# A change to a kernel

A Trainium2 kernel in raw Bass. Each change is traced through the code before it is run; then its result is given, and at the end why.

## The inputs

From the reference program:

~~~python
kernel_name = 'mk_audio_tower_d1_tok_audfeat256_r4_e2b839'
~~~

The reference program's inputs, by name, type and shape:

~~~text
x: float32 [64, 1, 10240]
L0_tok_conv0_w: float32 [128, 1, 10]
L0_tok_conv0_b: float32 [128]
L0_tok_conv1_w: float32 [128, 128, 8]
L0_tok_conv1_b: float32 [128]
L0_tok_conv2_w: float32 [128, 128, 4]
L0_tok_conv2_b: float32 [128]
L0_tok_conv3_w: float32 [128, 128, 4]
L0_tok_conv3_b: float32 [128]
L0_tok_n0_w: float32 [128]
L0_tok_n0_b: float32 [128]
L0_tok_n1_w: float32 [128]
L0_tok_n1_b: float32 [128]
L0_tok_n2_w: float32 [128]
L0_tok_n2_b: float32 [128]
L0_tok_n3_w: float32 [128]
L0_tok_n3_b: float32 [128]
L0_tok_n4_w: float32 [128]
L0_tok_n4_b: float32 [128]
L0_tok_mlp_w1: float32 [128, 512]
L0_tok_mlp_b1: float32 [512]
L0_tok_mlp_w2: float32 [512, 512]
L0_tok_mlp_b2: float32 [512]
L0_tok_mlp_w3: float32 [512, 1]
L0_tok_mlp_b3: float32 [1]
L0_attn_Wq: float32 [64, 64]
L0_attn_bq: float32 [64]
L0_attn_Wk: float32 [64, 64]
L0_attn_bk: float32 [64]
L0_attn_Wv: float32 [64, 64]
L0_attn_bv: float32 [64]
L0_ffn_route_id: int32 [64]
L0_ffn_Wi: float32 [128, 64]
L0_ffn_bi: float32 [128]
L0_ffn_Wr: float32 [2, 16, 128, 128]
L0_ffn_br: float32 [2, 16, 128]
L0_ffn_Ws: float32 [2, 1, 128, 128]
L0_ffn_bs: float32 [2, 1, 128]
L0_ffn_Wo: float32 [64, 128]
L0_ffn_bo: float32 [64]
~~~

## The kernel

This version passes the check below. Parts that the changes do not touch are left out, as marked.

~~~python
from contextlib import ExitStack
import concourse.bass as bass
from concourse import mybir
F32 = mybir.dt.float32
F32R = mybir.dt.float32r
BF16 = mybir.dt.bfloat16
I32 = mybir.dt.int32
ALU = mybir.AluOpType
ACT = mybir.ActivationFunctionType
AX = mybir.AxisListType
P = 128
B = 64
L = 10240
EPS = 1e-5
TEMP = 1e-5
T0, T1, T2, T3 = 2048, 512, 256, 128
K0, STR0 = 10, 5
LPAD = L + 6
GS = 4
NG = B // GS
HALF = T0 // 2
XW = STR0 * (HALF - 1) + K0 + 0
NTAP = K0 + 1
# ... lines 24 to 34 left out
EW = P + 1
D = 64
CB, CG, CN = 0, 3, 6
CG4, CN4, CM1, CM2, CW3, CBQ, CBK, CBI = 9, 10, 11, 15, 19, 23, 24, 25
NCOLS = 26
FAR = 1e30
W = 4
# ... lines 42 to 53 left out
FULL = conv_tiles(LOOP_FROM)
FULLN = norm_tiles(LOOP_FROM)
def before(g, tiles, full_from):
# ... lines 57 to 67 left out
def waits_behind(eng, sem, count, *others):
    others = [(s, c if isinstance(c, int) else eng.compute_val(c)) for s, c in others]
    eng.wait_ge(sem, count)
    for s, c in others:
        until(eng, s, c)
def each_iteration(eng, step, before_last=None):
# ... lines 74 to 82 left out
CHUNKS = 4
CH = HALF // CHUNKS
# ... lines 85 to 103 left out
def has(g, what):
    if not isinstance(g, int):
        return True
    return {"conv1": g < NG, "conv2": 0 <= g - 1 < NG, "conv3": 0 <= g - 2 < NG, "next": g + 1 < NG,
            "batch": 0 <= g - 1 and g <= LAST}[what]
def tiles_of(g, tiles, full):
    return tiles(g) if isinstance(g, int) else full
def audio_kernel(nc, a, out):
    with ExitStack() as ctx:
        F = ctx.enter_context(nc.sbuf_tensor("F", [P, B * T3], F32))
# ... lines 114 to 126 stand in the diff
    with ExitStack() as ctx:
        def sb(name, shape, dt=F32, at=None):
            return (at or ctx).enter_context(nc.sbuf_tensor(name, shape, dt))
        def sem(name):
            return outer.enter_context(nc.semaphore(name))
        convs = ctx.enter_context(ExitStack())
# ... lines 133 to 158 left out
            S = sb("S", [P, SR, 3, CH], BF16, st)
# ... lines 160 to 168 left out
        with ExitStack() as cv:
# ... lines 170 to 176 left out
            N = sb("N", [P, NRING, T1], F32, cv)
            AF = sb("AF", [P, NRING, T1], F32, cv)
        scratch = nc.dram_tensor("scratch", (ROWS, B * T0), BF16, kind="Internal").ap()
# ... lines 180 to 190 left out
        turned = sem("turned")
# ... lines 192 to 233 left out
        block = ctx.enter_context(nc.Block())
        @block.sync
        def _(sp):
            sp.dma_start(wraw[:, :, :], a["wconv"]).then_inc(w_in, 16)
            x = a["xpad"]
            halves = bass.AP(x.tensor, x.offset, [(LPAD, B), (STR0 * HALF, 2), (1, XW)])
            sp.dma_start(xs[:, :], halves).then_inc(x_in, 16)
            sp.wait_ge(tg_clear, 1)
            sp.wait_ge(gram_act, 1)
            for t in range(0, BLK, 2):
                sp.dma_start(TG[STR0 * t:STR0 * t + K0, t, :], Gs[0:K0, :]).then_inc(tg_in, 16)
            bias_row = Gs[K0:K0 + 1, :].unsqueeze(1).broadcast_to([1, BLK, NTAP])
            sp.dma_start(TG[BW:BW + 1, :, :], bias_row).then_inc(tg_in, 16)
            sp.wait_ge(ones_set, 2)
            for i in range(3 * NTAP, ROWS):
                sp.dma_start(scratch[i, :].rearrange("(p t) -> p t", p=P), ones_bf[:, :]).then_inc(ones_out, 16)
            for m in range(CHUNKS * NTAP):
                c, k = divmod(m, NTAP)
                sp.wait_ge(low_ready, m + 1)
                dst = scratch[k:3 * NTAP:NTAP, :].rearrange("i (p c t) -> c p i t", p=P, c=CHUNKS)[c]
                sp.dma_start(dst, S[:, m % SR, :, :]).then_inc(rows_out[m % SR], 16)
            sp.wait_ge(ones_out, 16 * (ROWS - 3 * NTAP))
            for i in range(SR):
                sp.wait_ge(rows_out[i], 16 * len(range(i, CHUNKS * NTAP, SR)))
            def load(clip, slot):
                for q in range(3):
                    src = scratch[:, bass.ds(clip * T0, T0)]
                    sp.dma_start(R[ROWS * q:ROWS * (q + 1), slot, :], src).then_inc(r_in[slot], 16)
            for s in range(4):
                load(s, s)
            with sp.Fori(0, NG - 1) as i:
                for s in range(4):
                    sp.wait_ge(conv0_done, i * 16 + (4 * s + 4))
                    load(i * 4 + (4 + s), s)
            sp.wait_ge(conv0_done, B * 4)
            for dst, name in ((raw1, "mlp1"), (raw2, "mlp2")):
                sp.dma_start(dst, a[name]).then_inc(mlp_in, 16)
        @block.gpsimd
        def _(pool):
            pool.wait_ge(x_in, 16)
            W = STEP_T * STR0
            def stage(i):
                for d in range(2):
                    waits_behind(pool, x_in, 16, (turned, i * 2 + (d - 1)))
                    nc.gpsimd.tensor_copy(xst[:, d, 0:W + 5], xs[:, bass.ds(i * (2 * W) + d * W, W + 5)]).then_inc(staged, 1)
# ... lines 279 to 284 left out
            def borders0(clip, slot):
                waits_behind(pool, x_in, 16, (h0_low, clip * 4 + 4), (conv1_done, clip - 1))
# ... lines 287 to 290 left out
            def square(g, par, n, tile):
# ... lines 292 to 296 left out
                nc.gpsimd.tensor_tensor(sqf[:, :], y, y, ALU.mult).then_inc(sq_done, 1)
# ... lines 298 to 311 left out
            def step(g, par):
                tiles = tiles_of(g, conv_tiles, FULL)
                norms = tiles_of(g, norm_tiles, FULLN)
                if has(g, "conv1"):
                    for s in range(3):
                        borders0(g * 4 + (s + 1), (s + 1) % 2)
                        square(g, par, s, tiles[s])
                first = 3 if has(g, "conv1") else 0
                squares = [lambda n=n: square(g, par, n, tiles[n]) for n in range(first, len(tiles))]
                edges = [lambda n=n: borders(g, n, norms[n]) for n in range(len(norms))]
                for f in edges[:2]:
                    f()
                if has(g, "conv1"):
                    order = edges[2:4] + squares[:1] + edges[4:]
                    if has(g, "next"):
                        order += [lambda: borders0(g * 4 + 4, 0)]
                    order += squares[1:]
                else:
                    order = edges[2:] + squares
                for work in order:
                    work()
            each_iteration(pool, step)
        @block.scalar
        def _(act):
# ... lines 336 to 355 left out
            def roots(c):
                act.wait_ge(inv_ready, c + 1)
                part = slice(c * CH, (c + 1) * CH)
# ... lines 359 to 371 left out
            def centre(g, par, n, tile):
# ... lines 373 to 375 left out
                src = CONV[bank_of(tile)]
# ... lines 377 to 380 left out
                bias = bc[:, level - 1:level]
# ... lines 382 to 384 left out
            def relu(g, par, n, tile):
# ... lines 386 to 389 left out
                src = N[:, slot, :]
                if level == 3:
                    dst = F[:, bass.ds((g - 3) * (GS * T3), GS * T3)]
                elif level == 1:
                    src = src.rearrange("p (q r) -> p r q", r=2)
                    dst = AF[:, slot, :].rearrange("p (r q) -> p r q", r=2)
                else:
                    src = src.rearrange("p (s q r) -> p r s q", r=2, s=2)
                    dst = AF[:, slot, :].rearrange("p (r s q) -> p r s q", r=2, s=2)
                if level != 3:
                    until(act, al_done, splits_before(g) + max(n - NRING + 1, 0))
                nc.scalar.activation(dst, src, ACT.Relu, scale=cols[:, CG + level - 1:CG + level],
                                     bias=cols[:, CN + level - 1:CN + level]).then_inc(relu_done, 1)
# ... lines 403 to 405 left out
            def step(g, par):
                tiles = tiles_of(g, conv_tiles, FULL)
                norms = tiles_of(g, norm_tiles, FULLN)
                conv1 = has(g, "conv1")
                if conv1:
                    for s in range(2):
                        for r in range(4):
                            relu0(g * 4 + (s + 1), (s + 1) % 2, r)
                        centre(g, par, s, tiles[s])
                if has(g, "batch"):
                    act.wait_ge(iv_done, g * 4)
                    until(act, parts_done, g * 5 - 8)
                    nc.scalar.activation(rs[:, :], iv[:, :], ACT.Sqrt).then_inc(rs_done, 1)
                if conv1:
                    for r in range(4):
                        relu0(g * 4 + 3, 1, r)
                    centre(g, par, 2, tiles[2])
                relus = [lambda n=n: relu(g, par, n, norms[n]) for n in range(len(norms))]
                centres = [lambda n=n: centre(g, par, n, tiles[n]) for n in range(3 if conv1 else 0, len(tiles))]
                ahead = [lambda r=r: relu0(g * 4 + 4, 0, r) for r in range(4)] if conv1 and has(g, "next") else []
                if conv1:
                    order = relus[:4] + centres[:1] + ahead[:1] + relus[4:5] + ahead[1:2] + relus[5:6] + centres[1:2] \
                        + relus[6:] + ahead[2:] + centres[2:]
                else:
                    order = relus + centres
                for work in order:
                    work()
            each_iteration(act, step)
        @block.vector
        def _(dve):
# ... lines 436 to 495 left out
            def inverse(c):
                part = slice(c * CH, (c + 1) * CH)
# ... lines 498 to 524 left out
            def split(g, par, n, tile):
# ... lines 526 to 531 left out
                if level == 1:
                    src = AF[:, slot, :].rearrange("p (r q) -> p r q", r=2)
                    hi, lo = (A1[:, part, :, s, 1:T2 + 1] for part in range(2))
                    until(dve, conv2_done, (g - 1) * 2)
                else:
                    src = AF[:, slot, :].rearrange("p (r s q) -> p r s q", r=2, s=2)
# ... lines 538 to 544 left out
            def step(g, par):
# ... lines 546 to 601 left out
        def _(pe):
            pe.wait_ge(c0_in, 16)
            pe.wait_ge(ones_set, 1)
            nc.tensor.matmul(bank[4][:, 0:NTAP], onesC[:, :], c0[:, :], start=True, stop=True).then_inc(gram_steps, 1)
            pe.wait_ge(gram_steps, 2)
            nc.tensor.matmul(bank[5][0:NTAP, 0:NTAP], c0c[:, :], c0c[:, :], start=True, stop=True).then_inc(gram_steps, 1)
# ... lines 608 to 611 left out
            def turn(i, d):
                waits_behind(pe, const_in, 80, (staged, i * 2 + (d + 1)), (xt0_ready, i * 2 + (d - 1)))
# ... lines 614 to 616 left out
                mm.then_inc(turned, 1)
# ... lines 618 to 660 left out
            def conv_small(g, level, s, fill):
# ... lines 662 to 664 left out
                first, buf, w = (8, A1, T2) if level == 2 else (12, A2, T3)
                dst = CONV[bank_of(tile)]
# ... lines 667 to 705 left out
            def step(g, par):
# ... lines 707 to 756 left out
            each_iteration(pe, step)
MLP_ORDER = ((2, 0), (1, 0), (1, 1), (2, 1), (1, 2), (1, 3), (2, 2), (2, 3))
PASSES = ((0, 0), (0, 1), (1, 0))
def mlp_order(i):
    return [t for t in MLP_ORDER if t[0] == 2 or not isinstance(i, int) or i + 1 < NG]
def mlp_before(i):
    return i * 8 + KC
def mlp_steps(eng, step):
    step(0, 0)
    step(1, 1)
    with eng.Fori(1, NG // 2 - 1) as i:
        for d in range(2):
# ... lines 769 to 775 stand in the diff
        def sb(name, shape, dt=F32):
            return ctx.enter_context(nc.sbuf_tensor(name, shape, dt))
        def sem(name):
            return outer.enter_context(nc.semaphore(name))
# ... lines 780 to 784 left out
        Lrow = sb("Lrow", [2, B * T3])
        mlp_setup = sem("mlp_setup")
        f_high = sem("f_high")
        f_low = sem("f_low")
        z_sums = sem("z_sums")
        z_gelu = sem("z_gelu")
        z_high = sem("z_high")
# ... lines 792 to 805 stand in the diff
                act.wait_ge(z_sums, n + 1)
                until(act, z_low, n - 3)
                b = CM1 + m if layer == 1 else CM2 + m
                nc.scalar.activation(Z[:, at, :], bank[at][:, :], ACT.Gelu, bias=cols[:, b:b + 1]).then_inc(z_gelu, 1)
            def logits(i, par):
                act.wait_ge(logit_sums, i * KC + KC)
                nc.scalar.activation(Lrow[:, bass.ds(i * DM, DM)], bank[4 + par][0:2, :], ACT.Copy).then_inc(logit_rows, 1)
            for m in range(KC):
                gelu(m, m, 1, m)
# ... lines 815 to 820 stand in the diff
            logits(NG - 1, (NG - 1) % 2)
        @block.vector
        def _(dve):
            def split_f(i, par):
                nc.vector.tensor_copy(Fp[:, par, 0, :], F[:, bass.ds(i * DM, DM)]).then_inc(f_high, 1)
                dve.wait_ge(f_high, i + 1)
                nc.vector.tensor_tensor(Fp[:, par, 1, :], F[:, bass.ds(i * DM, DM)], Fp[:, par, 0, :].bitcast(F32),
                                        ALU.subtract).then_inc(f_low, 1)
            def split_z(n, at, hi, lo):
# ... lines 830 to 832 left out
                nc.vector.tensor_tensor(lo, Z[:, at, :], hi.bitcast(F32), ALU.subtract).then_inc(z_low, 1)
# ... lines 834 to 836 left out
            nc.vector.tensor_tensor(W2[:, 1], raw2, W2[:, 0].bitcast(F32), ALU.subtract).then_inc(mlp_setup, 1)
# ... lines 838 to 840 left out
            def step(i, par):
                for j, (layer, m) in enumerate(mlp_order(i)):
                    n = mlp_before(i) + j
                    if layer == 1:
                        split_z(n, j % KC, Z1[:, 1 - par, 0, m, :], Z1[:, 1 - par, 1, m, :])
# ... lines 846 to 851 stand in the diff
        @block.tensor
        def _(pe):
            def chunk(n, at, layer, m, par):
                until(pe, z_gelu, n - 3)
                k = 0
                depth = 1 if layer == 1 else KC
                for kc in range(depth):
                    for w, x in PASSES:
# ... lines 860 to 863 left out
                        mm = nc.tensor.matmul(bank[at][:, :], lhs, rhs, start=(k == 0), stop=(k == 3 * depth - 1))
# ... lines 865 to 878 left out
            def step(i, par):
                order = mlp_order(i)
                for j, (layer, m) in enumerate(order):
                    n = mlp_before(i) + j
                    if j == 0:
                        pe.wait_ge(z_low, KC if isinstance(i, int) and i == 0 else i * 8 + 2)
                    if (layer, m) == (1, 0):
                        pe.wait_ge(f_low, i + 2)
                    chunk(n, j % KC, layer, m, par if layer == 2 else 1 - par)
                    if j == 0 and not (isinstance(i, int) and i == 0):
# ... lines 889 to 906 stand in the diff
        wi = sb("wi", [P, P])
# ... lines 908 to 925 stand in the diff
        sd = sb("sd", [P, W, 3, 3, GS])
        Xn = sb("Xn", [P, W, 2, P])
        H0 = sb("H0", [P, W, GS, D])
        Xc = sb("Xc", [P, W, 2, GS, D])
        Xa = sb("Xa", [P, W, 2, GS, D])
# ... lines 931 to 935 left out
        psum_ = sb("prob_sums", [P, W, 2, GS])
        PT = sb("PT", [P, W, GS, P])
        H1 = sb("H1", [P, W, GS, D])
        H1b = sb("H1b", [P, W, GS, D])
# ... lines 940 to 954 stand in the diff
        stats = [sem(f"stats{i}") for i in range(3)]
        moments = [sem(f"moments{i}") for i in range(3)]
        var_eps = [sem(f"var_eps{i}") for i in range(3)]
        root = [sem(f"root{i}") for i in range(3)]
# ... lines 959 to 978 left out
        h1_ready = sem("h1_ready")
# ... lines 980 to 982 left out
        experts_in = [sem(f"experts_in{h}") for h in range(W)]
        out_done = sem("out_done")
        o_ready = sem("o_ready")
        stored = [sem(f"stored{h}") for h in range(W)]
# ... lines 987 to 993 stand in the diff
        def each_round(eng, steps, behind_first=None):
            one = rounds(steps)
            one(0, ("attention",))
            if behind_first:
                behind_first()
            with eng.Fori(1, ROUNDS) as k:
                one(k, ("attention", "experts"))
            one(ROUNDS, ("experts",))
        def att(h):
            return bank[h]
        def exp(h):
            return bank[W + h]
# ... lines 1006 to 1013 stand in the diff
                sp.dma_start(dst, a[name]).then_inc(tail_in, 16)
            sp.wait_ge(experts_sum, 3)
            def fetch(k, h):
                sp.wait_ge(hidden_ready[2], k * W + (h + 1))
                for c in range(GS):
                    e = sp.value_load(route[0:1, bass.ds(k * (W * GS) + (h * GS + c), 1)], min_val=0, max_val=NE - 1)
                    for l in range(2):
                        sp.dma_start(GW[:, h, c, l, :], wx[:, l, bass.ds(e, 1), :].rearrange("p o w -> p (o w)"))\
                            .then_inc(experts_in[h], 16)
            with sp.Fori(0, NG // W) as k:
                for h in range(W):
                    fetch(k, h)
                for h in range(W):
                    sp.wait_ge(o_ready, k * W + (h + 1))
                    dst = out[bass.ds(k * (W * GS) + h * GS, GS)].rearrange("b c d -> c b d")
                    sp.dma_start(dst, O[:, h]).then_inc(stored[h], 16)
            for h in range(W):
# ... lines 1031 to 1078 stand in the diff
                    .then_inc(ft_ready, 1)
            def root_of(norm, n):
                def f(q, h):
                    act.wait_ge(var_eps[norm], q + 1)
                    nc.scalar.activation(sd[:, h, norm, 1, 0:n], sd[:, h, norm, 0, 0:n], ACT.Sqrt).then_inc(root[norm], 1)
                return f
            def first(q, h):
                act.wait_ge(norm_turned[0], q + 1)
                nc.scalar.activation(H0[:, h].rearrange("p b n -> p (b n)"), att(h)[:, 0:GS * D], ACT.Relu,
                                     scale=cols[:, CG4:CG4 + 1], bias=cols[:, CN4:CN4 + 1]).then_inc(h0_ready, 1)
            def turned(i):
                def f(q, h):
                    act.wait_ge(norm_turned[1 + i], q + 1)
                    nc.scalar.activation(XT[:, h, i].rearrange("p a c -> p (a c)"), (att, exp)[i](h)[:, 0:2 * P], ACT.Copy)\
                        .then_inc(xt_ready[i], 1)
                return f
            def queries_keys(q, h):
                act.wait_ge(qk_done, q + 1)
                for i, b in ((0, CBQ), (1, CBK)):
                    nc.scalar.activation(QK[:, h, i].rearrange("p a c -> p (a c)"), att(h)[:, i * 2 * P:(i + 1) * 2 * P],
                                         ACT.Identity, bias=cols[:, b:b + 1]).then_inc(qk_ready, 1)
            def probs(q, h):
                act.wait_ge(shift_ready, q + 1)
                for c in range(GS):
                    nc.scalar.activation(PR[:, h, c, :], att(h)[:, c * P:(c + 1) * P], ACT.Exp, scale=D ** -0.5,
                                         bias=mx[:, h, 1, c:c + 1], accum_out=psum_[:, h, 0, c:c + 1])\
# ... lines 1105 to 1109 left out
            def hidden0(q, h):
                act.wait_ge(hidden_done[0], q + 1)
                nc.scalar.activation(HF[:, h, 0].rearrange("p b c -> p (b c)"), exp(h)[:, :], ACT.Relu,
                                     bias=cols[:, CBI:CBI + 1]).then_inc(hidden_ready[0], 1)
            def hidden(l):
                def f(q, h):
                    act.wait_ge(hidden_done[1 + l], q + 1)
                    for c in range(GS):
                        clip = (c % 2) * 2 + c // 2
                        ins = nc.scalar.activation(HF[:, h, 1 + l, c, :], exp(h)[:, c * P:(c + 1) * P], ACT.Relu,
                                                   bias=GW[:, h, clip, l, P:EW])
# ... lines 1121 to 1143 stand in the diff
                    for j in range(n):
                        nc.vector.bn_stats(st[:, h, norm, j, :], src(h, j)).then_inc(stats[norm], 1)
                def aggr(q, h):
                    waits_behind(dve, tail_in, 128, (stats[norm], q * n + n))
                    for j in range(n):
                        nc.vector.bn_aggr(mv[:, h, norm, j, :], st[:, h, norm, j, :]).then_inc(moments[norm], 1)
                def eps(q, h):
                    dve.wait_ge(moments[norm], q * n + n)
                    nc.vector.tensor_scalar(sd[:, h, norm, 0, 0:n], mv[:, h, norm, 0:n, 1], unbias, EPS, ALU.mult, ALU.add)\
                        .then_inc(var_eps[norm], 1)
                def inv(q, h):
                    dve.wait_ge(root[norm], q + 1)
                    nc.vector.reciprocal(sd[:, h, norm, 2, 0:n], sd[:, h, norm, 1, 0:n]).then_inc(invroot[norm], 1)
                return [stat, aggr, eps, inv]
            def norm_pooled(q, h):
                dve.wait_ge(invroot[0], q + 1)
                for j in range(2):
                    nc.vector.tensor_scalar(Xn[:, h, j, :], att(h)[:, j * P:(j + 1) * P], mv[:, h, 0, j, 0:1],
                                            sd[:, h, 0, 2, j:j + 1], ALU.subtract, ALU.mult).then_inc(normed[0], 1)
            def layer_norm(i, src):
                def centre(q, h):
                    nc.vector.tensor_tensor(Xc[:, h, i], src(h), mv[:, h, 1 + i, :, 0:1].broadcast_to([P, GS, D]),
                                            ALU.subtract).then_inc(centred[i], 1)
# ... lines 1167 to 1173 left out
            def values(q, h):
                dve.wait_ge(qkv_done, q + 1)
                nc.vector.tensor_tensor(Vt[:, h], att(h)[:, 0:2 * P].rearrange("p (a c) -> p a c", a=2),
                                        bv[:, :].unsqueeze(1).broadcast_to([P, 2, P]), ALU.add).then_inc(v_ready, 1)
# ... lines 1178 to 1181 left out
            def shift(q, h):
                dve.wait_ge(max_done, q + 1)
                nc.vector.tensor_scalar(mx[:, h, 1, :], mx[:, h, 0, :], -D ** -0.5, None, ALU.mult).then_inc(shift_ready, 1)
            def inv_sums(q, h):
                dve.wait_ge(probs_ready, q * GS + GS)
                nc.vector.reciprocal(psum_[:, h, 1, :], psum_[:, h, 0, :]).then_inc(inv_sum, 1)
            def residual(q, h):
# ... lines 1189 to 1193 left out
                ins.then_inc(h1_ready, 1)
            def with_bias(q, h):
                dve.wait_ge(h1_ready, q + (1 + W))
                nc.vector.tensor_tensor(H1b[:, h], H1[:, h], bo[:, :].unsqueeze(1).broadcast_to([P, GS, D]), ALU.add)\
                    .then_inc(h1b_ready, 1)
            def outputs(q, h):
# ... lines 1200 to 1202 left out
                nc.vector.tensor_tensor(O[:, h].rearrange("p b d -> p (b d)"), exp(h)[:, 0:GS * D],
                                        H1b[:, h].rearrange("p b d -> p (b d)"), ALU.add).then_inc(o_ready, 1)
            def sum_experts():
                dve.wait_ge(tail_in, 128)
                for l in range(2):
                    nc.vector.tensor_tensor(wx[:, l], wx[:, l], wsh[:, l, :].unsqueeze(1).broadcast_to([P, NE, EW]), ALU.add)\
# ... lines 1209 to 1211 left out
                nc.vector.tensor_tensor(mats, mats, ident[:, :].unsqueeze(1).broadcast_to([P, 2 * NE, P]), ALU.add)\
                    .then_inc(experts_sum, 1)
            n0 = moments_of(0, 2, lambda h, j: att(h)[:, j * P:(j + 1) * P], pooled, P / (P - 1))
            n1 = moments_of(1, GS, lambda h, j: H0[:, h, j, :], h0_ready, 1.0)
            n2 = moments_of(2, GS, lambda h, j: H1[:, h, j, :], h1_ready, 1.0)
# ... lines 1217 to 1232 stand in the diff
                for c in range(GS):
                    mm = nc.tensor.transpose(att(h)[:, c * P:(c + 1) * P], Fs[:, h, c, :], ident[:, :])
                mm.then_inc(f_turned, 1)
            def pool_time(q, h):
                pe.wait_ge(ft_ready, q + 1)
                pe.wait_ge(wm_ready, q + 1)
                for c in range(GS):
                    pair, one = divmod(c, 2)
                    mm = nc.tensor.matmul(att(h)[one * D:(one + 1) * D, pair * P:(pair + 1) * P], WM[:, h, c, :],
                                          FT[:, h, c, :], start=True, stop=True)
                mm.then_inc(pooled, 1)
            def turn_pooled(q, h):
# ... lines 1245 to 1248 left out
            def turn_normed(i):
                def f(q, h):
                    pe.wait_ge(normed[1 + i], q + 1)
                    for j in range(2):
                        src = Xa[:, h, i, 2 * j:2 * j + 2, :].rearrange("p b d -> p (b d)")
                        mm = nc.tensor.transpose((att, exp)[i](h)[:, j * P:(j + 1) * P], src, ident[:, :])
                    mm.then_inc(norm_turned[1 + i], 1)
                return f
# ... lines 1257 to 1269 left out
            def scores(one):
                def f(q, h):
                    if one == 0:
                        pe.wait_ge(v_ready, q + 1)
                    else:
                        pe.wait_ge(half_scores, q + 1)
                    r = slice(one * D, (one + 1) * D)
                    for pair in range(2):
                        c = 2 * pair + one
                        mm = nc.tensor.matmul(att(h)[:, c * P:(c + 1) * P], QK[r, h, 0, pair, :], QK[r, h, 1, pair, :],
                                              start=True, stop=True)
                    mm.then_inc((half_scores, scores_done)[one], 1)
                return f
            def turn_probs(q, h):
# ... lines 1284 to 1287 left out
            def attend(q, h):
# ... lines 1289 to 1295 left out
            def hidden0(one):
                def f(q, h):
                    if one == 0:
                        pe.wait_ge(xt_ready[1], q + 1)
                    else:
                        pe.wait_ge(half_hidden, q + 1)
                    r = slice(one * D, (one + 1) * D)
                    nc.tensor.matmul(exp(h)[:, one * 2 * P:(one + 1) * 2 * P], wi[r, :],
                                     XT[r, h, 1].rearrange("p a c -> p (a c)"), start=True, stop=True)\
                        .then_inc((half_hidden, hidden_done[0])[one], 1)
                return f
            def hidden(l):
                def f(q, h):
                    pe.wait_ge(hidden_ready[l], q + 1)
                    if l == 0:
                        fetched(q, h)
                    for c in range(GS):
                        clip = (c % 2) * 2 + c // 2
                        mm = nc.tensor.matmul(exp(h)[:, c * P:(c + 1) * P], GW[:, h, clip, l, 0:P],
                                              HF[:, h, l, c, :], start=True, stop=True)
                    mm.then_inc(hidden_done[1 + l], 1)
                return f
            def outputs(q, h):
                pe.wait_ge(hidden_ready[2], q + (1 + W))
                for c in range(GS):
                    clip = (c % 2) * 2 + c // 2
                    mm = nc.tensor.matmul(exp(h)[:, clip * D:(clip + 1) * D], HF[:, h, 2, c, :], wo[:, :], start=True,
                                          stop=True)
                mm.then_inc(out_done, 1)
# ... lines 1325 to 1333 stand in the diff
def bank_of(tile):
    return 2 if tile[0] == 3 else tile[1] % 2
def left_before(g, n):
    bank = bank_of(tiles_of(g, conv_tiles, FULL)[n])
    for back in range(4):
        tiles = FULL if not isinstance(g, int) else conv_tiles(g - back) if g >= back else []
        for m in reversed(range(n if back == 0 else len(tiles))):
            if bank_of(tiles[m]) == bank:
                return convs_before(g - back) + (m + 1)
    return 0
def late(g):
    return [t for t in tiles_of(g, conv_tiles, FULL) if t[0] != 1] if not isinstance(g, int) or g >= 0 else []
# ... lines 1346 to 1355 left out
def patches(xs, i, d):
    w = STEP_T * STR0
    first = xs[:, bass.ds(i * (2 * w) + d * w, w + STR0)]
    return bass.AP(first.tensor, first.offset, [(XW, P), (STR0, STEP_T), (1, K0)])
def kernel(**x):
# ... lines 1361 to 1367 left out
    rows = np.zeros((K0ROWS, 2, P), f)
    kind = np.zeros((K0ROWS, 4), f)
    for q in range(3):
        for part in range(3):
# ... lines 1372 to 1382 left out
    two = lambda v: np.concatenate([v, v])
# ... lines 1384 to 1397 left out
    arrays.update({
        "mlp1": x["tok_mlp_w1"], "mlp2": x["tok_mlp_w2"].reshape(KC, P, DM).transpose(1, 0, 2),
        "b3": np.repeat(x["tok_mlp_b3"][:, None], B, 0),
        "iota": np.tile(np.append(np.arange(D), FAR).astype(f), (P, 1)),
# ... lines 1402 to 1415 left out
~~~

## The check

Each version is built for the chip and then run in the instruction-level simulator with its race detector on. The run must end, and the outputs must be finite and agree with the reference within bounds. A version can fail by a data race, a semaphore race, a deadlock, NaN or inf, wrong values, a read of memory that it has not written, or a refusal by the build. The simulator fills memory that was never written with NaN and refuses most reads of bytes that still belong to an earlier tile. The race detector takes semaphore waits and drains, with what follows from them, as order. Queue order serves between TensorE's matmuls and transposes, except in the row-tile case below; on another engine it does not order a compute instruction's write after an earlier compute instruction's read, whatever the distance. It also counts as data races, when nothing orders them, two engines on one PSUM bank and 32-partition quadrant, reads included; two matmuls from different row tiles of one tiling mode into one bank and quadrant; and two Pool instructions in which different Q7 cores both read or both write the same 16 partitions, the cores being counted from each operand's start partition. A wait on an engine's compute instruction covers its earlier compute instructions. Most reads of SBUF or PSUM bytes last written under another tensor's name are refused, padding included.

## Change 1, to the kernel above

~~~diff
--- before.py
+++ after.py
@@ -114,13 +114,20 @@
         cols = ctx.enter_context(nc.sbuf_tensor("cols", [P, NCOLS], F32))
         ident = ctx.enter_context(nc.sbuf_tensor("ident", [P, P], F32))
         LG = ctx.enter_context(nc.sbuf_tensor("LG", [B, 2, T3], F32))
+        b3 = ctx.enter_context(nc.sbuf_tensor("b3", [B, 1], F32))
+        iota = ctx.enter_context(nc.sbuf_tensor("iota", [P, D + 1], F32))
+        csT = ctx.enter_context(nc.sbuf_tensor("csT", [P, B, 2], F32))
+        WM = ctx.enter_context(nc.sbuf_tensor("WM", [P, W, GS, D], F32))
+        wm_ready = ctx.enter_context(nc.semaphore("wm_ready"))
+        halves = [Half(nc, ctx, i) for i in range(2)]
+        shared = (LG, b3, iota, csT, WM, wm_ready, halves)
         bank = [ctx.enter_context(nc.psum_tensor(f"bank{i}", [P, 512], F32)) for i in range(8)]
         with ExitStack() as mlp:
             weights = [mlp.enter_context(nc.sbuf_tensor(*x)) for x in
                        (("R", [P, 4, T0], BF16), ("W1", [P, 2, DM], F32R), ("W3", [P, KC, P], F32R))]
             convolutions(nc, a, ctx, bank, F, cols, ident, weights)
-            importance_mlp(nc, ctx, bank, F, cols, LG, weights)
-        pool_attend_experts(nc, a, ctx, bank, F, cols, ident, LG, out)
+            importance_mlp(nc, a, ctx, bank, F, cols, ident, shared, weights)
+        pool_attend_experts(nc, a, ctx, bank, F, cols, ident, shared, out)
 def convolutions(nc, a, outer, bank, F, cols, ident, mlp_weights):
     R, W1, W3 = mlp_weights
     raw1, raw2 = raw_weights(R)
@@ -769,7 +776,70 @@
             step(i * 2 + d, d)
     step(NG - 2, 0)
     step(NG - 1, 1)
-def importance_mlp(nc, outer, bank, F, cols, LG, weights):
+class Half:
+    def __init__(self, nc, ctx, i):
+        self.rows = slice(i * B // 2, (i + 1) * B // 2)
+        self.logits_in, self.steps, self.turned, self.ready = (
+            ctx.enter_context(nc.semaphore(f"{name}{i}")) for name in ("logits_in", "imp_steps", "cs_turned", "csT_ready"))
+def importance_buffers(sb, i):
+    return [sb(f"{name}{i}", [B, width]) for name, width in
+            (("imp", T3), ("impn", T3), ("isum", 2), ("ones", T3), ("cs", T3 + 1))]
+def importance_add(nc, dve, half, buffers, LG):
+    imp, impn, isum, ones, cs = buffers
+    r = half.rows
+    nc.vector.memset(ones[r, :], 1.0).then_inc(half.steps, 1)
+    nc.vector.memset(cs[r, 0:1], 0.0).then_inc(half.steps, 1)
+    dve.wait_ge(half.logits_in, 32)
+    nc.vector.tensor_tensor(impn[r, :], LG[r, 0, :], LG[r, 1, :], ALU.add).then_inc(half.steps, 1)
+def importance_sigmoid(nc, act, half, buffers, b3):
+    imp, impn, isum, ones, cs = buffers
+    act.wait_ge(half.steps, 3)
+    nc.scalar.activation(imp[half.rows, :], impn[half.rows, :], ACT.Sigmoid, bias=b3[half.rows, :])\
+        .then_inc(half.steps, 1)
+def importance_cumulate(nc, dve, half, buffers):
+    imp, impn, isum, ones, cs = buffers
+    r = half.rows
+    dve.wait_ge(half.steps, 4)
+    nc.vector.tensor_scalar(impn[r, :], imp[r, :], TEMP, None, ALU.add).then_inc(half.steps, 1)
+    dve.wait_ge(half.steps, 5)
+    nc.vector.tensor_reduce(isum[r, 0:1], impn[r, :], AX.X, ALU.add).then_inc(half.steps, 1)
+    dve.wait_ge(half.steps, 6)
+    nc.vector.reciprocal(isum[r, 1:2], isum[r, 0:1]).then_inc(half.steps, 1)
+    dve.wait_ge(half.steps, 7)
+    nc.vector.tensor_scalar(imp[r, :], impn[r, :], isum[r, 1:2], float(D), ALU.mult, ALU.mult).then_inc(half.steps, 1)
+    dve.wait_ge(half.steps, 8)
+    nc.vector.tensor_tensor_scan(cs[r, 1:T3 + 1], ones[r, :], imp[r, :], 0.0, ALU.mult, ALU.add).then_inc(half.steps, 1)
+def importance_turn(nc, pe, half, buffers, ident, banks):
+    imp, impn, isum, ones, cs = buffers
+    r = half.rows
+    pe.wait_ge(half.steps, 9)
+    for s in range(2):
+        nc.tensor.transpose(banks[s][:, 0:B // 2], cs[r, 1 - s:1 - s + T3], ident[r, r]).then_inc(half.turned, 1)
+def importance_out(nc, act, half, csT, banks):
+    act.wait_ge(half.turned, 2)
+    for s in range(2):
+        nc.scalar.activation(csT[:, half.rows, s], banks[s][:, 0:B // 2], ACT.Copy).then_inc(half.ready, 1)
+def pooling_weights(nc, pool, half, shared, E, steps, before, q, h, free=None):
+    LG, b3, iota, csT, WM, wm_ready, halves = shared
+    E1, E2, E3 = E
+    c = csT[:, bass.ds(q * GS, GS), :].rearrange("p b s -> p (b s)")
+    shape = [P, 2 * GS, D + 1]
+    nc.gpsimd.tensor_tensor(E1[:, :, :], c.unsqueeze(2).broadcast_to(shape),
+                            iota[:, :].unsqueeze(1).broadcast_to(shape), ALU.subtract).then_inc(steps, 1)
+    waits_behind(pool, half.ready, 2, (steps, before + 1))
+    nc.gpsimd.tensor_scalar(E2[:, :, :], E1[:, :, :], FAR, 0.0, ALU.min, ALU.max).then_inc(steps, 1)
+    pool.wait_ge(steps, before + 2)
+    nc.gpsimd.tensor_tensor(E3[:, :, :, :].rearrange("p b s n -> p (b s) n"), E2[:, :, 0:D], E2[:, :, 1:D + 1],
+                            ALU.subtract).then_inc(steps, 1)
+    pool.wait_ge(steps, before + 3)
+    if free:
+        free()
+    nc.gpsimd.tensor_tensor(WM[:, h], E3[:, :, 0, :], E3[:, :, 1, :], ALU.subtract).then_inc(wm_ready, 1)
+def pooling_buffers(sb, i):
+    return [sb(f"{name}{i}", [P, *shape]) for name, shape in
+            (("cs_less_n", (2 * GS, D + 1)), ("above", (2 * GS, D + 1)), ("steps_between", (GS, 2, D)))]
+def importance_mlp(nc, a, outer, bank, F, cols, ident, shared, weights):
+    LG, b3, iota, csT, WM, wm_ready, halves = shared
     R, W1, W3 = weights
     raw1, raw2 = raw_weights(R)
     with ExitStack() as ctx:
@@ -792,14 +862,26 @@
         z_low = sem("z_low")
         logit_sums = sem("logit_sums")
         logit_rows = sem("logit_rows")
-        logits_in = sem("logits_in")
+        imp_in = sem("imp_in")
+        wm_steps = sem("wm_steps_mlp")
+        half, buffers, E = halves[0], importance_buffers(sb, 0), pooling_buffers(sb, 0)
         block = ctx.enter_context(nc.Block())
         @block.sync
         def _(sp):
-            sp.wait_ge(logit_rows, NG)
-            for r in range(2):
-                sp.dma_start(LG[:, r, :], Lrow[r:r + 1, :].rearrange("p (b t) -> p b t", b=B)).then_inc(logits_in, 16)
-            sp.wait_ge(logits_in, 32)
+            for dst, name in ((b3[:, :], "b3"), (iota[:, :], "iota")):
+                sp.dma_start(dst, a[name]).then_inc(imp_in, 16)
+            for i, hf in enumerate(halves):
+                sp.wait_ge(logit_rows, (i + 1) * NG // 2)
+                for r in range(2):
+                    src = Lrow[r:r + 1, i * B // 2 * T3:(i + 1) * B // 2 * T3].rearrange("p (b t) -> p b t", t=T3)
+                    sp.dma_start(LG[hf.rows, r, :], src).then_inc(hf.logits_in, 16)
+            sp.wait_ge(halves[1].logits_in, 32)
+        @block.gpsimd
+        def _(pool):
+            pool.wait_ge(imp_in, 32)
+            pool.wait_ge(half.ready, 2)
+            for q in range(W):
+                pooling_weights(nc, pool, half, shared, E, wm_steps, q * 3, q, q)
         @block.scalar
         def _(act):
             def gelu(n, at, layer, m):
@@ -815,6 +897,11 @@
             def step(i, par):
                 for j, (layer, m) in enumerate(mlp_order(i)):
                     gelu(mlp_before(i) + j, j % KC, layer, m)
+                    if isinstance(i, int) and (i, j) == (NG - 2, 3):
+                        act.wait_ge(imp_in, 32)
+                        importance_sigmoid(nc, act, half, buffers, b3)
+                    if isinstance(i, int) and (i, j) == (NG - 1, 1):
+                        importance_out(nc, act, half, csT, bank[6:8])
                     if j == 1 and not (isinstance(i, int) and i == 0):
                         logits(i - 1, 1 - par)
             mlp_steps(act, step)
@@ -846,6 +933,10 @@
                     else:
                         until(dve, logit_sums, i * KC + (m - 3))
                         split_z(n, j % KC, Z2[:, 0, m, :], Z2[:, 1, m, :])
+                    if isinstance(i, int) and (i, j) == (NG - 2, 1):
+                        importance_add(nc, dve, half, buffers, LG)
+                    if isinstance(i, int) and (i, j) == (NG - 2, 6):
+                        importance_cumulate(nc, dve, half, buffers)
                 if not isinstance(i, int) or i + 2 < NG:
                     split_f(i + 2, par)
             mlp_steps(dve, step)
@@ -889,18 +980,20 @@
                         logits(i - 1, 1 - par, 3)
                     elif layer == 2 and m > 0:
                         logits(i, par, m - 1)
+                    if isinstance(i, int) and (i, j) == (NG - 1, 0):
+                        importance_turn(nc, pe, half, buffers, ident, bank[6:8])
             mlp_steps(pe, step)
             logits(NG - 1, (NG - 1) % 2, 3)
-def pool_attend_experts(nc, a, outer, bank, F, cols, ident, LG, out):
+def pool_attend_experts(nc, a, outer, bank, F, cols, ident, shared, out):
     with ExitStack() as ctx:
         def sb(name, shape, dt=F32):
             return ctx.enter_context(nc.sbuf_tensor(name, shape, dt))
         def sem(name):
             return outer.enter_context(nc.semaphore(name))
+        LG, b3, iota, csT, WM, wm_ready, halves = shared
+        half, buffers, E = halves[1], importance_buffers(sb, 1), pooling_buffers(sb, 1)
         ROUNDS = NG // W
         route = sb("route", [1, B], I32)
-        b3 = sb("b3", [B, 1])
-        iota = sb("iota", [P, D + 1])
         wattn = sb("wattn", [P, 3, P])
         bv = sb("bv", [P, P])
         bo = sb("bo", [P, D])
@@ -908,18 +1001,8 @@
         wo = sb("wo", [P, D])
         wx = sb("wx", [P, 2, NE, EW])
         wsh = sb("wsh", [P, 2, EW])
-        imp = sb("imp", [B, T3])
-        impn = sb("impn", [B, T3])
-        isum = sb("isum", [B, 2])
-        ones = sb("ones", [B, T3])
-        cs = sb("cs", [B, T3 + 1])
-        csT = sb("csT", [P, B, 2])
         Fs = sb("Fs", [P, W, GS, T3])
         zero = sb("zero", [P, 2 * GS])
-        E1 = sb("E1", [P, 2 * GS, D + 1])
-        E2 = sb("E2", [P, 2 * GS, D + 1])
-        E3 = sb("E3", [P, GS, 2, D])
-        WM = sb("WM", [P, W, GS, D])
         FT = sb("FT", [P, W, GS, P])
         st = sb("st", [P, W, 3, GS, 6])
         mv = sb("mv", [P, W, 3, GS, 2])
@@ -940,15 +1023,10 @@
         GW = sb("GW", [P, W, GS, 2, EW])
         HF = sb("HF", [P, W, 3, GS, P])
         O = sb("O", [P, W, GS, D])
-        imp_in = sem("imp_in")
         tail_in = sem("tail_in")
         experts_sum = sem("experts_sum")
-        imp_steps = sem("imp_steps")
-        cs_turned = sem("cs_turned")
-        csT_ready = sem("csT_ready")
         f_staged = sem("f_staged")
         wm_steps = sem("wm_steps")
-        wm_ready = sem("wm_ready")
         f_turned = sem("f_turned")
         ft_ready = sem("ft_ready")
         pooled = sem("pooled")
@@ -987,7 +1065,9 @@
         def rounds(steps):
             def one(k, parts):
                 for part, step in steps:
-                    if part in parts:
+                    if part == "once" and isinstance(k, int) and k == 0:
+                        step()
+                    elif part in parts:
                         for h in range(W):
                             step((k if part == "attention" else k - 1) * W + h, h)
             return one
@@ -1006,8 +1086,6 @@
         block = ctx.enter_context(nc.Block())
         @block.sync
         def _(sp):
-            for dst, name in ((b3[:, :], "b3"), (iota[:, :], "iota")):
-                sp.dma_start(dst, a[name]).then_inc(imp_in, 16)
             for dst, name in ((wattn[:, :, :], "attn"), (bv[:, :], "bv"),
                               (bo[:, :], "bo"), (wi[:, :], "wi"), (wo[:, :], "wo"), (wx[:, :, :, :], "wr"),
                               (wsh[:, :, :], "ws"), (route[:, :], "route")):
@@ -1031,48 +1109,31 @@
                 sp.wait_ge(stored[h], (ROUNDS + 1) * 16)
         @block.gpsimd
         def _(pool):
-            nc.gpsimd.memset(ones[:, :], 1.0).then_inc(imp_steps, 1)
-            nc.gpsimd.memset(cs[:, 0:1], 0.0).then_inc(imp_steps, 1)
-            nc.gpsimd.memset(E3[:, :, :, :], 0.0).then_inc(h1_ready, W)
+            nc.gpsimd.memset(H0[:, :, 0, 0:1], 0.0).then_inc(h1_ready, W)
             for h in range(W):
                 nc.gpsimd.memset(O[:, h, 0, 0:1], 0.0).then_inc(stored[h], 16)
             nc.gpsimd.memset(Fs[:, :, 0, 0:1], 0.0).then_inc(f_turned, W)
-            nc.gpsimd.memset(WM[:, :, 0, 0:1], 0.0).then_inc(pooled, W)
+            nc.gpsimd.memset(FT[:, :, 0, 0:1], 0.0).then_inc(pooled, W)
             nc.gpsimd.memset(HF[:, :, 0, 0, 0:1], 0.0).then_inc(hidden_ready[2], W)
             nc.gpsimd.memset(zero[:, :], 0.0).then_inc(wm_steps, 1)
-            pool.wait_ge(csT_ready, 2)
             pool.wait_ge(wm_steps, 1)
-            pool.wait_ge(imp_in, 32)
             def stage(q, h):
                 pool.wait_ge(f_turned, q + 1)
                 src = F[:, bass.ds(q * DM, DM)].rearrange("p (b t) -> p b t", b=GS)
                 nc.gpsimd.tensor_tensor(Fs[:, h], src, zero[:, 0:GS].unsqueeze(2).broadcast_to([P, GS, T3]), ALU.add)\
                     .then_inc(f_staged, 1)
             def weights(q, h):
-                c = csT[:, bass.ds(q * GS, GS), :].rearrange("p b s -> p (b s)")
-                shape = [P, 2 * GS, D + 1]
-                nc.gpsimd.tensor_tensor(E1[:, :, :], c.unsqueeze(2).broadcast_to(shape),
-                                        iota[:, :].unsqueeze(1).broadcast_to(shape), ALU.subtract).then_inc(wm_steps, 1)
-                waits_behind(pool, csT_ready, 2, (wm_steps, q * 3 + 2))
-                nc.gpsimd.tensor_scalar(E2[:, :, :], E1[:, :, :], 0.0, None, ALU.max).then_inc(wm_steps, 1)
-                pool.wait_ge(wm_steps, q * 3 + 3)
-                nc.gpsimd.tensor_tensor(E3[:, :, :, :].rearrange("p b s n -> p (b s) n"), E2[:, :, 0:D], E2[:, :, 1:D + 1],
-                                        ALU.subtract).then_inc(wm_steps, 1)
-                pool.wait_ge(wm_steps, q * 3 + 4)
-                pool.wait_ge(pooled, q + 1)
-                nc.gpsimd.tensor_tensor(WM[:, h], E3[:, :, 0, :], E3[:, :, 1, :], ALU.subtract).then_inc(wm_ready, 1)
-            with pool.Fori(0, ROUNDS) as k:
+                pooling_weights(nc, pool, half, shared, E, wm_steps, q * 3 + (1 - 3 * W), q, h,
+                                lambda: pool.wait_ge(pooled, q + 1))
+            for h in range(W):
+                stage(h, h)
+            pool.wait_ge(half.ready, 2)
+            with pool.Fori(1, ROUNDS) as k:
                 for step in (stage, weights):
                     for h in range(W):
                         step(k * W + h, h)
         @block.scalar
         def _(act):
-            act.wait_ge(imp_steps, 3)
-            act.wait_ge(imp_in, 32)
-            nc.scalar.activation(imp[:, :], impn[:, :], ACT.Sigmoid, bias=b3[:, :]).then_inc(imp_steps, 1)
-            act.wait_ge(cs_turned, 2)
-            for s in range(2):
-                nc.scalar.activation(csT[:, :, s], bank[s][:, 0:B], ACT.Copy).then_inc(csT_ready, 1)
             def features(q, h):
                 act.wait_ge(f_turned, q + (1 + W))
                 nc.scalar.activation(FT[:, h], att(h)[:, :].rearrange("p (b c) -> p b c", b=GS), ACT.Copy)\
@@ -1121,23 +1182,14 @@
                     ins.then_inc(hidden_ready[1 + l], 1)
                 return f
             A, E = "attention", "experts"
-            each_round(act, [(A, features), (A, root_of(0, 2)), (E, root_of(2, GS)), (A, first), (E, turned(1)),
+            each_round(act, [(A, features), (A, root_of(0, 2)),
+                             ("once", lambda: importance_sigmoid(nc, act, half, buffers, b3)),
+                             (E, root_of(2, GS)), (A, first),
+                             ("once", lambda: importance_out(nc, act, half, csT, bank[6:8])), (E, turned(1)),
                              (A, root_of(1, GS)), (E, hidden0), (A, turned(0)), (A, queries_keys), (E, hidden(0)),
                              (E, hidden(1)), (A, probs), (A, probs_t)])
         @block.vector
         def _(dve):
-            nc.vector.tensor_tensor(impn[:, :], LG[:, 0, :], LG[:, 1, :], ALU.add).then_inc(imp_steps, 1)
-            dve.wait_ge(imp_steps, 4)
-            nc.vector.tensor_scalar(impn[:, :], imp[:, :], TEMP, None, ALU.add).then_inc(imp_steps, 1)
-            dve.wait_ge(imp_steps, 5)
-            nc.vector.tensor_reduce(isum[:, 0:1], impn[:, :], AX.X, ALU.add).then_inc(imp_steps, 1)
-            dve.wait_ge(imp_steps, 6)
-            nc.vector.reciprocal(isum[:, 1:2], isum[:, 0:1]).then_inc(imp_steps, 1)
-            dve.wait_ge(imp_steps, 7)
-            nc.vector.tensor_scalar(imp[:, :], impn[:, :], isum[:, 1:2], float(D), ALU.mult, ALU.mult).then_inc(imp_steps, 1)
-            dve.wait_ge(imp_steps, 8)
-            nc.vector.tensor_tensor_scan(cs[:, 1:T3 + 1], ones[:, :], imp[:, :], 0.0, ALU.mult, ALU.add)\
-                .then_inc(imp_steps, 1)
             def moments_of(norm, n, src, ready, unbias):
                 def stat(q, h):
                     dve.wait_ge(ready, q + (1 if norm == 1 else 1 + W))
@@ -1217,16 +1269,14 @@
             c1, s1 = layer_norm(0, lambda h: H0[:, h])
             c2, s2 = layer_norm(1, lambda h: H1[:, h])
             A, E = "attention", "experts"
-            each_round(dve, [(E, n2[0]), (A, n0[0]), (E, n2[1]), (A, n0[1]), (A, n0[2]), (E, n2[2]), (A, n0[3]), (A, norm_pooled),
+            each_round(dve, [(E, n2[0]), (A, n0[0]),
+                             ("once", lambda: importance_add(nc, dve, half, buffers, LG)), (E, n2[1]), (A, n0[1]), (A, n0[2]), (E, n2[2]), (A, n0[3]), (A, norm_pooled),
+                             ("once", lambda: importance_cumulate(nc, dve, half, buffers)),
                              (E, c2), (E, n2[3]), (E, s2), (A, n1[0]), (A, n1[1]), (A, n1[2]), (A, c1), (A, n1[3]), (A, s1),
                              (E, with_bias), (A, values), (A, maxima), (A, shift), (E, outputs), (A, inv_sums),
                              (A, residual)], sum_experts)
         @block.tensor
         def _(pe):
-            pe.wait_ge(imp_steps, 9)
-            for s in range(2):
-                nc.tensor.transpose(bank[s][:, 0:B], cs[:, 1 - s:1 - s + T3], ident[0:B, 0:B]).then_inc(cs_turned, 1)
-            pe.wait_ge(csT_ready, 2)
             def turn_features(q, h):
                 pe.wait_ge(h1_ready, q + 1)
                 pe.wait_ge(f_staged, q + 1)
@@ -1325,9 +1375,12 @@
             def fetched(q, h):
                 pe.wait_ge(experts_in[h], (q + -h) * (2 * GS * 16 // W) + 2 * GS * 16)
             A, E = "attention", "experts"
-            each_round(pe, [(A, turn_features), (A, pool_time), (A, turn_pooled), (E, turn_normed(1)), (E, hidden0(0)),
+            each_round(pe, [(A, turn_features), (A, pool_time), (A, turn_pooled),
+                            ("once", lambda: importance_turn(nc, pe, half, buffers, ident, bank[6:8])),
+                            (E, turn_normed(1)), (E, hidden0(0)),
                             (E, hidden0(1)), (A, turn_normed(0)), (A, queries_keys), (E, hidden(0)), (A, values),
-                            (A, scores(0)), (A, scores(1)), (E, hidden(1)), (E, outputs), (A, turn_probs), (A, attend)])
+                            (A, scores(0)), (A, scores(1)), (E, hidden(1)), (E, outputs), (A, turn_probs), (A, attend)],
+                       lambda: pe.wait_ge(half.ready, 2))
 def raw_weights(R):
     flat = R[:, :, :].bitcast(F32).rearrange("p s t -> p (s t)")
     return flat[:, 0:DM], flat[:, DM:DM + KC * DM].rearrange("p (k n) -> p k n", k=KC)
~~~

### Trace

1. The diff, hunk by hunk.
- Top level: `b3`, `iota`, `csT`, `WM`, `wm_ready` and two `Half` objects (rows 0:32 and 32:64, semaphores `logits_in`, `steps`, `turned`, `ready`) are shared by both blocks.
- New helpers: `importance_add`, `_sigmoid`, `_cumulate`, `_turn`, `_out`, `pooling_weights` (E1, E2, E3, `WM[:, h]`); the clamp becomes min `FAR`, max 0.
- MLP block: SP loads `b3`, `iota` and `LG` per half; Pool builds `WM` for q = 0..3; ACT, DVE and PE run half 0 inside steps 14 and 15, on `bank[6:8]`.
- Tail: buffers of half 1; `"once"` steps in round 0; seed memsets move from E3 and `WM` to `H0` and `FT`; the Pool loop starts at k = 1; PE loses the opening wait on `csT_ready` and gains `pe.wait_ge(half.ready, 2)` behind round 0.

2. Half 0, counts. NG = 16. SP waits `logit_rows` >= 8, loads rows 0:32 from `Lrow` columns 0:4096, and `logits_in0` reaches 32. ACT issues `logits(7)` in step 8, well before DVE waits at (14, 1). `steps0`: two memsets give 2, the add 3, Sigmoid 4, five DVE steps 5..9. The add's increment follows the memsets on a FIFO queue, so a wait for 3 has one meaning. The scan reads `ones` behind `wait_ge(half.steps, 8)`, which covers the memsets. Half 1 waits `logit_rows` >= 16 and has its own semaphore.

3. Can the inserted waits form a cycle in the MLP block? Step 14 has 8 entries, since 15 < 16; step 15 keeps the four layer-2 entries, so (15, 0) and (15, 1) exist. ACT waits `steps` >= 3 after gelu (14, 3). DVE issues the add after `split_z` (14, 1), which needs only earlier ACT work. DVE waits for 4 after (14, 6); ACT reaches Sigmoid after gelu n = 14·8+KC+3, which waits `z_low` >= n−3, met by entry (14, 0). PE waits for 9 after chunk (15, 0); DVE's entry (14, 6) is layer 2, m = 2, waiting `logit_sums` >= 14·4−1, which PE gave at (14, 0). ACT waits `turned` >= 2 after gelu (15, 1), and PE issues the transposes before chunk (15, 1). Every wait points backwards.

4. Banks 6 and 7 in the MLP block. Chunks use `bank[j % KC]`, 0..3, and logits `bank[4 + par]`, 4 and 5. The transposes write banks 6 and 7, columns 0:32; ACT reads after `turned` >= 2. No other engine touches these banks in this block. The operands `cs[0:32, ...]` and `ident[0:32, 0:32]` both start at partition 0.

5. Pool in the MLP block. It waits `imp_in` >= 32 and `ready` >= 2, then reads `csT` clips 0..15, inside rows 0:32. For q = 0, before = 0: waits 1, 2, 3. For q = 3, before = 9: waits 10, 11, 12. Is the next E1 write ordered after the last E1 read? Yes, `wait_ge(steps, before + 2)` of the previous q. Is the next E3 write ordered after the `WM` instruction that read E3? That one increments `wm_ready`, but the waits on `steps` for the later E1 and E2 instructions cover earlier Pool instructions. All operands start at partition 0. Min with 1e30 alters nothing: the `FAR` column gives about −1e30, clamped to 0.

6. Pool in the tail. The `zero` memset gives `wm_steps` = 1. For q = 4, before = 12 + 1 − 12 = 1, the first wait is 2; for q = 15, before = 34, the last wait is 37 = 1 + 12·3. `free` waits `pooled` >= q+1; with the seed of 4, value 5 means `pool_time(0)` has read `WM[:, 0]`. `wm_ready` stands at 4 on entry and PE waits q+1. Clips 16..31 come from half 0, 32..63 from half 1, read after `pool.wait_ge(half.ready, 2)`. Round 0 attention needs `stage(0..3)`, issued before that wait, so no cycle arises.

7. The moved seeds. `H0` memset gives `h1_ready` 4; PE's `turn_features` waits on it, and ACT's `first` follows through `norm_turned[0]`. The `FT` memset increments `pooled`, and ACT's `features` writes `FT[:, h]` after `f_turned` >= q+5. What orders the two? `f_turned` is seeded by the `Fs` memset, which precedes the `FT` memset, but value 5 needs PE's increment, which waits `f_staged`. `stage` is a later Pool instruction, so that wait covers the `FT` memset. The same chain puts the seed of `pooled` before PE's increments.

8. Half 1 operands. `LG[32:64]`, `impn1`, `b3[32:64]`, `ones1`, `imp1` all start at partition 32, so the two SBUF inputs of each DVE instruction share a quadrant. The transposes take `cs1[32:64, ...]` and `ident[32:64, 32:64]`, the identity block, at row position 32. The two go to different banks. `logits_in1` was already 32 when the MLP block ended.

9. Banks 6 and 7 in round 0 of the tail. They are `exp(2)` and `exp(3)`, and round 0 runs attention only. PE's first expert write is `turn_normed(1)` in round 1, behind `pe.wait_ge(half.ready, 2)`, so ACT's copies are done. The attention work is on banks 0..3. Between half 0's copies out of these banks and half 1's transposes lies the block boundary; the code of `nc.Block` is not printed, and ACT's later `ft_ready`, awaited in `pool_time`, covers the copies regardless.

10. Cycle check in round 0. DVE adds after `n0[0]`; ACT's Sigmoid follows `root_of(0, 2)`, which needs `n0[2]`, unblocked. DVE's cumulate follows `norm_pooled` and needs the Sigmoid, already issued. PE turns after `turn_pooled`, ACT copies after `first`, which needs only `norm_turned[0]`. The removed opening wait on `csT_ready` guarded banks 0 and 1, which the importance path no longer uses.

11. Space. The outer scope grows by 4 + 260 + 512 + 4096 bytes per partition, about 4.9 KiB, now live during the convolutions. The MLP block adds about 8.3 KiB on top of `F` (32 KiB), `R` (16 KiB) and `Lrow` (32 KiB). The convolution buffers are left out, so the total cannot be formed. Eight semaphores replace four, plus `wm_steps_mlp`; most declarations are left out too.

12. Weighing. No cycle, miscount or unordered access shows in the printed lines. The riskiest new access is PE's reuse of banks 6 and 7 after ACT's `importance_out`, closed by `pe.wait_ge(half.ready, 2)`; next is the `FT` memset, closed through `f_staged`. What remains is space during the convolutions, which cannot be added up. The forecast is a pass.

Verdict before the run: it passes the check (chance of passing: 74 in 100).

### Result

The version passed the check.

## Why change 1 passed

A near version failed with a data race:

~~~text
RaceCondition: Serialization hazard (Pool instruction with Q7 core 0 writing SBUF partitions 32-47 then Pool instruction with Q7 core 2 writing SBUF partitions 32-47): the earlier instruction is Pool instruction #774 and engine Pool is only synchronized with Pool instructions through #772 when the current instruction issues; two Q7 cores both reading, or both writing, the same 16 SBUF partitions at the same time can corrupt data and hang the Pool engine (seen on trn2 hardware). Make the Pool engine wait for the earlier instruction's completion before it issues the current one.
Earlier instruction:
[cut]
~~~

From that version to this one:

~~~diff
--- before.py
+++ after.py
@@ -785,11 +785,9 @@
     return [sb(f"{name}{i}", [B, width]) for name, width in
             (("imp", T3), ("impn", T3), ("isum", 2), ("ones", T3), ("cs", T3 + 1))]
-def importance_prepare(nc, half, buffers):
-    imp, impn, isum, ones, cs = buffers
-    nc.gpsimd.memset(ones[half.rows, :], 1.0).then_inc(half.steps, 1)
-    nc.gpsimd.memset(cs[half.rows, 0:1], 0.0).then_inc(half.steps, 1)
 def importance_add(nc, dve, half, buffers, LG):
     imp, impn, isum, ones, cs = buffers
     r = half.rows
+    nc.vector.memset(ones[r, :], 1.0).then_inc(half.steps, 1)
+    nc.vector.memset(cs[r, 0:1], 0.0).then_inc(half.steps, 1)
     dve.wait_ge(half.logits_in, 32)
     nc.vector.tensor_tensor(impn[r, :], LG[r, 0, :], LG[r, 1, :], ALU.add).then_inc(half.steps, 1)
@@ -881,5 +879,4 @@
         @block.gpsimd
         def _(pool):
-            importance_prepare(nc, half, buffers)
             pool.wait_ge(imp_in, 32)
             pool.wait_ge(half.ready, 2)
@@ -1113,5 +1110,4 @@
         @block.gpsimd
         def _(pool):
-            importance_prepare(nc, half, buffers)
             nc.gpsimd.memset(H0[:, :, 0, 0:1], 0.0).then_inc(h1_ready, W)
             for h in range(W):
~~~

The weak place is the filling of `ones` and `cs` for `halves[1]`, whose `rows` are 32:64. Before change 1, Pool ran `nc.gpsimd.memset(ones[:, :], 1.0)` from partition 0, like its neighbours, so one core wrote each group of 16 partitions. Now `importance_add` issues `nc.vector.memset(ones[r, :], 1.0)` and `nc.vector.memset(cs[r, 0:1], 0.0)` on VectorE, and every printed Pool operand starts at partition 0.

The near version kept both on Pool: `importance_prepare(nc, half, buffers)` stood directly before `nc.gpsimd.memset(H0[:, :, 0, 0:1], 0.0)`, with no wait. The rule comes from the check and the message: two Q7 cores may not write the same 16 partitions unsynchronized, and cores are counted from the operand's start partition. A memset starting at 32 puts core 0 on partitions 32-47; one starting at 0 puts core 2 there. The pair is likely the `cs` memset (#774) and the `H0` memset.

The message reports corruption and hangs seen on trn2. Neither version was run on the chip.

The trace in hindsight. Steps 5 to 7 and 9 decided it. Step 5's "All operands start at partition 0" touches the Q7 rule, but no step saw that the memsets on rows 32:64 needed to leave Pool or to have a Pool wait or an explicit drain behind them.

Step 3 is false twice. "met by entry (14, 0)": `z_low` >= n−3 is met by entry n−4, which is (13, 7). "which PE gave at (14, 0)": with KC = 4 and one increment per `logits` call, 55 comes at (13, 7) and 56 at (14, 0). Both waits still point backwards.

Steps 3 and 4 rested on left-out lines: KC and PE's `logits`. Step 11's two totals are slightly wrong: its terms sum to 4,872 bytes, about 4.8 KiB and not 4.9, and the buffers added to the MLP block sum to 8,268 bytes, about 8.1 KiB and not 8.3. The pass settles step 11's doubt on space and semaphores.

To carry over. When work is split into partition halves, check each Pool instruction whose operand starts above partition 0 against its unwaited Pool neighbours. The check counts Q7 cores from the start partition, so two cores can land on the same 16 partitions.
